# A change to a kernel

A Trainium2 kernel in raw Bass. Each change is traced through the code before it is run; then its result is given, and at the end why.

## The inputs

From the reference program:

~~~python
kernel_name = 'mk_adaln_ffn_d2_seqx_r2_8f540e'
~~~

The reference program's inputs, by name, type and shape:

~~~text
x: float32 [4, 1024, 1024]
fside_BxSxS_0: float32 [4, 1024, 1024]
cond_512: float32 [4, 256]
L0_cond_w: float32 [1024]
L0_cond_u: float32 [1024]
L0_ffn_weight: float32 [1024, 1024]
L0_ffn_scale_weight: float32 [1024]
L0_ffn_bias: float32 [1024]
L1_cond_w: float32 [1024]
L1_cond_u: float32 [1024]
L1_ffn_norm_w: float32 [1024]
L1_ffn_router_w: float32 [32, 1024]
L1_ffn_w1: float32 [32, 1024, 1024]
L1_ffn_w2: float32 [32, 512, 1024]
L1_ffn_sg: float32 [1024, 1024]
L1_ffn_su: float32 [1024, 1024]
L1_ffn_sd: float32 [1024, 1024]
~~~

## The kernel

This version passes the check below. Parts that the changes do not touch are left out, as marked.

~~~python
import concourse.bass as bass
from concourse import mybir
from contextlib import ExitStack
import numpy as np
BATCH, SEQ, CH, COND = 4, 1024, 1024, 256
EXPERTS, TOPK, INNER = 32, 4, 512
SHARED = 1024
P = 128
CB = CH // P
TOK = BATCH * SEQ
TT = TOK // P
BLOCKS = BATCH * CB
HALF = SEQ // 2
HT = HALF // P
HALVES = TOK // HALF
PIECE = CB * P
FILLS_PER_UNIT = 8
UNITS_PER_HALF = BLOCKS // HALVES
STEPS = FILLS_PER_UNIT * UNITS_PER_HALF
ROUTED_TILES = TOK * TOPK // P + EXPERTS
SLOT_TILES = ROUTED_TILES + 2
PUT_FILLS = 2
PUTS = 4
GROUPS = 6
GC = CB * 2 * INNER // 4
HC = GC // 2
PIECES = 10
SLOTS = 4
AHEAD = SLOTS - 1
def step_l(o):
    return 0 if o == 0 else 2 * o - 1
def step_d(o):
    return 2 * o + 2 if o < CB - 1 else 2 * CB - 1
def step_g(j):
    return 2 * CB + 2 * j
L_AT = {step_l(o): o for o in range(CB)}
FIRST_RANK = 2 * CB + 5
D_AT = {step_d(o): o for o in range(CB)}
def adaln_moe(nc, x_t, side_t, cond, w_all, u_all, lin_sb, norm_w, router_t, shared_w, expert_w, out):
    f32, f32r, bf16 = mybir.dt.float32, mybir.dt.float32r, mybir.dt.bfloat16
    i32, u32 = mybir.dt.int32, mybir.dt.uint32
    ALU, ACT, AX = mybir.AluOpType, mybir.ActivationFunctionType, mybir.AxisListType
    ds = bass.ds
    ratio_dram = nc.dram_tensor("ratio_dram", (BLOCKS * P, SEQ), f32).ap()
    gated_dram = nc.dram_tensor("gated_dram", (BLOCKS * P, SEQ), f32).ap()
    rows_dram = nc.dram_tensor("rows_dram", (TOK + P, CH), f32).ap()
    slots_dram = nc.dram_tensor("slots_dram", (SLOT_TILES * P, 4), i32).ap()
    split_dram = nc.dram_tensor("split_dram", (STEPS * 2 * P, PIECE), i32).ap()
    ctx = ExitStack()
    with ctx:
        def sb(name, cols, dt=f32):
            return ctx.enter_context(nc.sbuf_tensor(name, [P, cols], dt))
        def sem(name):
            return ctx.enter_context(nc.semaphore(name))
        OP = CB * HALF
        with nc.sbuf_tensor("plain", [P, 6 * OP + 2 * SLOTS * PIECE], f32) as plain:
            plain = plain[:, :]
        halves = sb("halves", 6 * OP + 2 * SLOTS * PIECE, f32r)
        chi, clo, zhi, zlo, ahi_s, alo_s = (halves[:, i * OP:(i + 1) * OP] for i in range(6))
        piece = [[halves[:, 6 * OP + (2 * i + j) * PIECE:6 * OP + (2 * i + j + 1) * PIECE] for j in range(2)]
                 for i in range(SLOTS)]
        piece_in = [[plain[:, 6 * OP + (2 * i + j) * PIECE:6 * OP + (2 * i + j + 1) * PIECE] for j in range(2)]
                    for i in range(SLOTS)]
        raw_w = [plain[:, 2 * OP + m * PIECE:2 * OP + (m + 1) * PIECE] for m in range(4)]
        split_w = [halves[:, 4 * OP + 2 * m * PIECE:4 * OP + 2 * (m + 1) * PIECE] for m in range(4)]
        split_part = lambda m, part: split_w[m].rearrange("p (j w c) -> p w j c", j=2, w=2)[:, part]
        C1 = [plain[:, 2 * OP + o * HALF:2 * OP + (o + 1) * HALF] for o in range(CB)]
        ZROWS = plain[:, 0:OP].rearrange("p (t c) -> p t c", t=HT)
        EW = GROUPS * GC
        whi, wlo = halves[:, 0:EW], halves[:, EW:2 * EW]
        xhi, xlo = halves[:, 2 * EW:2 * EW + 1024], halves[:, 2 * EW + 1024:2 * EW + 2048]
        ahi, alo = halves[:, 2 * EW + 2048:2 * EW + 2560], halves[:, 2 * EW + 2560:2 * EW + 3072]
        SCAN = 8 * SEQ
        part0 = SCAN + OP
        work = sb("work", part0 + 11 * HALF)
        K, X, EK, EKV, W, F, G, N = (work[:, i * SEQ:(i + 1) * SEQ] for i in range(8))
        RES = work[:, SCAN:part0]
        neg_ident = RES[:, 0:P]
        Z0, Z1, SQ, RS, OV, R, SG, XL0, XL1, RL0, RL1 = (work[:, part0 + i * HALF:part0 + (i + 1) * HALF] for i in range(11))
        XL, RL, Z, T = [XL0, XL1], [RL0, RL1], [Z0, Z1], SQ
        stage = work[:, 0:EW]
        hx = work[:, EW:EW + 1024]
        y = work[:, EW + 1024:EW + 2048]
        act = work[:, EW + 2048:EW + 2560]
        entry = work[:, part0 + 7 * HALF:part0 + 7 * HALF + TT * TOPK * 4].bitcast(i32)
        where = work[:, part0 + 8 * HALF:part0 + 8 * HALF + TT * TOPK].bitcast(i32)
        slots = work[:, part0 + 9 * HALF:part0 + 9 * HALF + 4 * SLOT_TILES].bitcast(i32)
        RESET, LG, CAND, INCL = K, X, EK, plain[:, OP:OP + SEQ]
        HOT = [EKV, W, F, G]
        chosen = N[:, 0:512].bitcast(bf16)
        small, rampf, rev, ramp128, ends = (N[:, 512 + i * 32:512 + (i + 1) * 32] for i in range(5))
        tops = N[:, 768:768 + TOPK * TT]
        EXP30 = float(np.exp(np.float32(30.0)))
        acc = sb("acc", TT * EXPERTS)
        GT = SLOT_TILES
        gains = acc[:, 0:GT]
        decay = sb("decay", 2 * BLOCKS)
        uu = sb("uu", 2 * BLOCKS)
        open_part, past, edge, cap, low = (sb(name, 2 * BLOCKS) for name in ("open_part", "past", "edge", "cap", "low"))
        edge_in = sb("edge_in", 2)
        ww = sb("ww", 2 * CB)
        lsb = sb("lsb", 2 * CB)
# ... lines 103 to 106 left out
        before = sb("before", P, bf16)
# ... lines 108 to 118 left out
        ps = [ctx.enter_context(nc.psum_tensor(f"ps{i}", [P, 1024], f32)) for i in range(4)]
        bank = lambda i: ps[i // 2][:, (i % 2) * 512:(i % 2) * 512 + 512]
        Z_BANK, OUT_BANK, SUM_BANK, LOGIT_BANK = (bank(i) for i in range(4, 8))
# ... lines 122 to 136 left out
        ONE_AHEAD = (
# ... lines 138 to 143 left out
        put_sem = [sem(f"put_out{i}") for i in range(PUTS)]
        puts_before = lambda q: 16 if q < PUT_FILLS else 0
        xl_sem = [sem(f"xl_in{i}") for i in range(2)]
        w_in = [sem(f"w_in{q}") for q in range(GROUPS)]
        block = ctx.enter_context(nc.Block())
        def apart(eng):
            eng.sem_inc(s["apart"], 1)
        def wait(eng, name, value):
            if not (isinstance(value, int) and value <= 0):
                eng.wait_ge(s[name], value)
        def arrived(h, k):
            return (h * (STEPS // SLOTS) + (k // SLOTS + 1)) * 16
        def cl_arrived(h, c):
            return (h * CB + (c // 2 + 1)) * 16
        def rl_arrived(h, o):
            return (h * CB + (CB // 2 + o // 2 + 1)) * 16
        def before_all(h):
            return isinstance(h, int) and h < 0
        def final(h, which=HALVES - 1):
            return isinstance(h, int) and h == which
        def number(step, first):
            return L_AT[step] if first and step < 2 * CB else step - CB
        def products(h, first):
            return [(i, number(i, first)) for i in range(STEPS) if not (first and i in D_AT)]
        def x_added(h, o, first):
            return h * STEPS + (number(step_l(o), first) + 1)
        def summed(h, o):
            return (h + 1) * STEPS + ((o if final(h) else step_d(o)) - CB + 1)
        def scaled_gate(h, j):
            return h * STEPS + (CB + 2 * j + 1)
        PREP = 2 + 3 * BATCH
        def half_rows(h, o):
            return ds((h // 2 * CB + o) * P, P), ds(h % 2 * HALF, HALF)
        def parts(q):
            n = HC if q < 4 else GC
            return [slice(at, at + n) for at in range(q * GC, (q + 1) * GC, n)]
        def expert_loop(eng, opening, head, tile, close):
            eng.wait_ge(s["gains_set"], 1)
# ... lines 182 to 187 left out
            with eng.Fori(1, EXPERTS) as e:
                first = eng.value_load(cuts[0:1, ds(e - 1, 1)], min_val=0, max_val=ROUTED_TILES - 2) + 2
                end = eng.value_load(cuts[0:1, ds(e, 1)], min_val=1, max_val=ROUTED_TILES - 2) + 2
                head(first, e)
                with eng.If(first + 1 < end):
                    with eng.Fori(first + 1, end) as g:
                        tile(g, e)
            close(eng.value_load(cuts[0:1, EXPERTS - 1:EXPERTS], min_val=1, max_val=ROUTED_TILES - 2) + 1)
        def with_halves(eng, unit, fill, tail, alone, weights=lambda: None):
# ... lines 197 to 199 left out
            def last_alone(i):
                fill(-1, STEPS - FILLS_PER_UNIT + i, first=False, prev=False, next_=True)
                alone(last, i)
                if i == FILLS_PER_UNIT - 1:
                    weights()
            unit(last, last_alone)
            for q in range(UNITS_PER_HALF):
                unit(2 * UNITS_PER_HALF + q, lambda i: fill(0, q * FILLS_PER_UNIT + i, first=True, prev=False, next_=True))
            with eng.Fori(1, HALVES - 2) as h:
                for q in range(UNITS_PER_HALF):
                    unit(h * UNITS_PER_HALF + (2 * UNITS_PER_HALF + q),
                         lambda i: fill(h, q * FILLS_PER_UNIT + i, first=False, prev=True, next_=True))
            for h in range(HALVES - 2, HALVES):
                for i in range(STEPS):
                    fill(h, i, first=False, prev=True, next_=h < HALVES - 1)
            tail()
        @block.sync
        def _(sp):
            for name in ONE_AHEAD:
                sp.sem_inc(s[name], 1)
            for done in split_sem:
                sp.sem_inc(done, 1)
            sp.sem_inc(s["split_pe"], 4)
            sp.sem_inc(s["split_lo"], 2)
            sp.dma_start(ww[:, :], w_all).then_inc(s["cond_in"], 16)
            sp.dma_start(work[:, 0:BATCH * COND], cond.to_broadcast([P, BATCH * COND])).then_inc(s["cond_in"], 16)
            for dst, src in ((uu, u_all), (lsb, lin_sb), (nrm, norm_w), (rw, router_t)):
                sp.dma_start(dst[:, :], src).then_inc(s["consts_in"], 16)
            def load_piece(h, k, step):
                for j in range(2):
                    wait(sp, "chunk" if j == 0 else "product", h * STEPS + (k - SLOTS + 1))
                    sp.dma_start(piece[k % SLOTS][j].bitcast(i32), split_dram[(2 * step + j) * P:(2 * step + j + 1) * P, :])\
                        .then_inc(piece_sem[k % SLOTS][j], 16)
            first_half = [(k, i) for i, k in products(0, True)]
            def next_piece(h, k, first, next_):
                ahead = k + AHEAD
                if ahead < STEPS - CB:
                    load_piece(h, ahead, dict(first_half)[ahead] if first else ahead + CB)
                else:
                    load_piece(h, ahead, ahead - (STEPS - CB) if next_ else step_d(ahead - (STEPS - CB)))
            def load_cl(h, c):
                rows, cols = half_rows(h, c)
                if c < 2:
                    wait(sp, "c1", (h - 1) * CB + (CB - 2 + c + 1))
                else:
                    wait(sp, "c_lo", h * CB + (c - 1))
                sp.wait_ge(s["gated_out"], ((h // 2) * CB + (c + 1)) * 16 + 1)
                sp.dma_start(RL[c % 2], gated_dram[rows, cols]).then_inc(rl_sem[c % 2], 16)
            def load_rl(h, o):
                rows, cols = half_rows(h, o)
                if o < 2:
                    sp.wait_ge(s["c_lo"], h * CB + (CB - 2 + o + 1))
                else:
                    sp.wait_ge(s["c1"], h * CB + (o - 1))
                if o == 0:
                    sp.wait_ge(s["ratio_out"], (h // 2 + 1) * CB * 16 + 1)
                sp.dma_start(RL[o % 2], ratio_dram[rows, cols]).then_inc(rl_sem[o % 2], 16)
            def load_xl(h, o):
                rows, cols = half_rows(h, o)
                wait(sp, "res", h * CB + (o - 1))
                sp.dma_start(XL[o % 2], x_t[rows, cols]).then_inc(xl_sem[o % 2], 16)
            def fill(h, i, first, prev, next_):
                if not before_all(h) and any(i == a for a, _ in products(h, first)):
                    next_piece(h, number(i, first), first, next_)
                if not before_all(h):
                    for o in range(CB):
                        if i == step_l(o):
                            load_xl(h, o)
                        if i == step_l(o):
                            load_rl(h, o)
                        if prev and i == step_d(o) + 3:
                            store_out(h - 1, o)
                    if i == 2 * CB + 2:
                        store_rows(h)
                if final(h, HALVES - 2) and i == 2:
                    store_zeros()
                if next_:
                    for c in range(CB):
                        if i == STEPS - CB + max(c - 1, 0):
                            load_cl(h + 1, c)
            def store_rows(h):
                sp.wait_ge(s["z_copy"], h * CB + CB)
                sp.dma_start(rows_dram[ds(h * HALF, HALF), :].rearrange("(t p) c -> p t c", p=P), ZROWS).then_inc(s["z_out"], 16)
            def store_zeros():
                sp.wait_ge(s["zero_set"], 1)
                sp.dma_start(rows_dram[TOK:TOK + P, :], K).then_inc(s["zero_out"], 16)
            def store_out(h, o):
                sp.wait_ge(s["o_copy"], h * CB + (o + 2))
                to = out[ds(h * HALF, HALF), o * P:(o + 1) * P].rearrange("(t p) c -> p t c", p=P)
                sp.dma_start(to, RS.rearrange("p (t c) -> p t c", c=P)).then_inc(s["o_out"], 16)
            def unit(u, fill):
                for i in range(FILLS_PER_UNIT):
                    fill(i)
            def tail():
                for o in range(CB):
                    if o + AHEAD < CB:
                        load_piece(HALVES, o + AHEAD - CB, step_d(o + AHEAD))
                    if o:
                        store_out(HALVES - 1, o - 1)
                store_out(HALVES - 1, CB - 1)
            def load_raw(u, m):
                sp.wait_ge(s["split_pe"], u * 4 + (m + 1))
                sp.dma_start(raw_w[m], shared_w[ds((u * 4 + m) * P, P), :]).then_inc(raw_sem[m], 16)
            def alone(u, i):
                if isinstance(u, int):
                    return
                if i == 4:
                    load_raw(u + 1, 0)
                    load_raw(u + 1, 1)
                if i == 7:
                    load_raw(u + 1, 2)
                    load_raw(u + 1, 3)
            def weights():
                for m in range(4):
                    sp.wait_ge(split_sem[m], 8 * 16 + 1)
                for k, i in first_half[:AHEAD]:
                    load_piece(0, k, i)
            sp.wait_ge(s["prep"], 1)
            sp.dma_start(K, side_t[0:P, :]).then_inc(s["k_in"], 16)
            sp.wait_ge(s["gated"], 1)
            sp.dma_start(X, x_t[0:P, :]).then_inc(s["x_in"], 16)
            for m in range(4):
                load_raw(0, m)
            with_halves(sp, unit, fill, tail, alone, weights)
            def load_weights(j):
                for q in range(GROUPS):
                    sp.wait_ge(s["w_lo"], (j - 1) * PIECES + (2 * q + 3 if q < 4 else q + 6))
                    sp.dma_start(stage[:, q * GC:(q + 1) * GC],
                                 expert_w[ds((j * GROUPS + q) * P, P), :]).then_inc(w_in[q], 16)
            sp.wait_ge(s["entry_ready"], 1)
            sp.wait_ge(s["read_out"], HALVES * STEPS)
            for q in range(GROUPS):
                sp.dma_start(stage[:, q * GC:(q + 1) * GC], expert_w[q * P:(q + 1) * P, :]).then_inc(w_in[q], 16)
            load_weights(1)
            for q in range(PUTS):
                sp.wait_ge(put_sem[q], 16 * (TT // PUTS * TOPK) + puts_before(q))
            sp.dma_start(slots.rearrange("p (t w) -> p t w", w=4),
                         slots_dram.rearrange("(t p) w -> p t w", p=P)).then_inc(s["slots_in"], 16)
            with sp.Fori(2, EXPERTS) as j:
                load_weights(j)
        @block.gpsimd
        def _(pool):
# ... lines 342 to 355 left out
            def gather_rows(g):
                pool.tensor_copy(row_idx[:, :], slots[:, ds(g * 4, 1)]).then_inc(s["row_idx_set"], 1)
                pool.wait_ge(s["row_idx_set"], g + 1)
                apart(pool)
                pool.indirect_dma_start(hx, None, rows_dram[:, :],
                                        bass.IndirectOffsetOnAxis(row_idx[:, :].bitcast(u32), 0)).then_inc(s["rows_in"], 16)
            def add_rows(g):
                pool.wait_ge(s["y_hi"], g + 2)
                pool.wait_ge(s["y_lo"], g + 2)
                pool.wait_ge(s["y_out"], 16 * (g + 1))
                pool.tensor_copy(add_idx[:, :], slots[:, ds(g * 4, 1)]).then_inc(s["add_idx_set"], 1)
                pool.wait_ge(s["add_idx_set"], g + 1)
                apart(pool)
                pool.indirect_dma_start(out[:, :], bass.IndirectOffsetOnAxis(add_idx[:, :].bitcast(u32), 0),
                                        y, None, compute_op=ALU.add).then_inc(s["y_out"], 16)
            def put_entries(t, par):
                idx, val = put_idx[:, par * TOPK:(par + 1) * TOPK], put_val[:, par * TOPK * 4:(par + 1) * TOPK * 4]
                done_before = t * (16 * TOPK) + puts_before(par)
                if not isinstance(done_before, int) or done_before:
                    pool.wait_ge(put_sem[par], done_before)
                t = t * PUTS + par
# ... lines 377 to 383 left out
            def empty_slots():
# ... lines 385 to 392 left out
                for q in range(PUT_FILLS):
                    n = SLOT_TILES // PUT_FILLS
                    pool.dma_start(slots_dram[q * n * P:(q + 1) * n * P, :].rearrange("(t p) w -> p t w", p=P),
                                   slots[:, 4 * q * n:4 * (q + 1) * n].rearrange("p (t w) -> p t w", w=4))\
                        .then_inc(put_sem[q], 16)
            def fill(h, i, first, prev, next_):
                if final(h) and i == FIRST_RANK + 1:
                    empty_slots()
                if final(h, HALVES - 2) and i == 2:
                    pool.wait_ge(s["zero_set"], 1)
                    pool.dma_start(out[TOK:TOK + P, :], K).then_inc(s["y_out"], 16)
            fill(HALVES - 2, 2, first=False, prev=True, next_=True)
            fill(HALVES - 1, FIRST_RANK + 1, first=False, prev=True, next_=False)
            pool.wait_ge(s["entry_ready"], 1)
            for q in range(PUT_FILLS):
# ... lines 408 to 431 left out
        def _(sc):
# ... lines 433 to 438 left out
            def sigmoid(place, src, steps, n, out_sem, bias=0.0):
                sc.activation(place, src, ACT.Exp, scale=-1.0, bias=bias).then_inc(s[steps], 1)
                sc.wait_ge(s[steps], n * 2 + 1)
                sc.activation(place, place, ACT.Ln, bias=ones[:, 0:1]).then_inc(s[steps], 1)
                sc.wait_ge(s[steps], n * 2 + 2)
                sc.activation(place, place, ACT.Exp, scale=-1.0).then_inc(s[out_sem], 1)
            def side_exp(u):
                sc.wait_ge(s["kc"], u + 1)
                sc.activation(EK, EK, ACT.Exp).then_inc(s["ek"], 1)
            def load_side(u):
                wait(sc, "wv_done", 2 * u)
                sc.dma_start(K, side_t[ds(u % BLOCKS * P, P), :]).then_inc(s["k_in"], 16)
            def load_x(u):
                sc.wait_ge(s["gated"], u + 1)
                sc.dma_start(X, x_t[ds(u % BLOCKS * P, P), :]).then_inc(s["x_in"], 16)
            def unit(u, fill):
                fill(0)
                def edges(l):
                    at = ds(u + l * BLOCKS, 1)
                    sc.wait_ge(s["h_fwd"], u * 2 + l + 1)
                    apart(sc)
                    sc.activation(edge_in[:, 0:1], F[:, SEQ - 1:SEQ], ACT.Copy, scale=edge[:, at]).then_inc(s["h_edge"], 1)
                    sc.wait_ge(s["nf"], u * 2 + l + 1)
                    apart(sc)
                    sc.activation(edge_in[:, 1:2], G[:, SEQ - 1:SEQ], ACT.Copy, scale=edge[:, at]).then_inc(s["n_edge"], 1)
                def euk(l):
                    if l == 0:
                        sc.wait_ge(s["ratio"], u + 1)
                    else:
                        sc.wait_ge(s["gated_raw"], u + 1)
                    apart(sc)
                    sc.activation(W, K, ACT.Exp, bias=uu[:, ds(u + l * BLOCKS, 1)]).then_inc(s["euk"], 1)
                def inverse(l):
                    sc.wait_ge(s["den"], u * 2 + l + 1)
                    if l == 0:
                        sc.wait_ge(s["ratio_out"], u * 16 + 1)
                    else:
                        sc.wait_ge(s["gated_out"], (u + 1) * 16 + 1)
                    sc.activation(N, F, ACT.Ln).then_inc(s["g_ln"], 1)
                    sc.wait_ge(s["g_ln"], u * 2 + l + 1)
                    sc.activation(N, N, ACT.Exp, scale=-1.0).then_inc(s["g_inv"], 1)
                edges(0)
                euk(0)
                sc.wait_ge(s["x_in"], (u + 1) * 16)
                sigmoid(X, X, "sig_steps", u, "sig_x")
                fill(1)
                fill(2)
                inverse(0)
                fill(3)
                sc.wait_ge(s["gated"], u + 2)
                sc.dma_start(gated_dram[ds(u * P, P), :], N).then_inc(s["gated_out"], 16)
                load_x(u + 1)
                fill(4)
                edges(1)
                euk(1)
                fill(5)
                fill(6)
                inverse(1)
                load_side(u + 1)
                fill(7)
                side_exp(u + 1)
                sc.wait_ge(s["ratio"], u + 2)
                sc.dma_start(ratio_dram[ds(u * P, P), :], N).then_inc(s["ratio_out"], 16)
            def split_raw_hi(u, m):
                sc.wait_ge(raw_sem[m], (u + 1) * 16)
                sc.wait_ge(split_sem[m], u * 16 + 1)
                sc.activation(split_part(m, 0), raw_w[m].rearrange("p (j c) -> p j c", j=2), ACT.Copy).then_inc(s["split_hi"], 1)
            def split_raw_lo(u, m):
                sc.wait_ge(s["split_pe"], u * 4 + (m + 5))
                sc.activation(split_part(m, 1), ps[m % 2][:, :].rearrange("p (j c) -> p j c", j=2), ACT.Copy)\
                    .then_inc(s["split_lo"], 1)
                sc.wait_ge(s["split_lo"], u * 4 + (m + 3))
                sc.dma_start(split_dram[ds((u * 4 + m) * (2 * P), 2 * P), :].rearrange("(j p) c -> p j c", p=P),
                             split_w[m].bitcast(i32).rearrange("p (j c) -> p j c", j=2)).then_inc(split_sem[m], 16)
            def alone(u, i):
                for m in range(4):
                    if i == 3 * (m // 2):
                        split_raw_hi(u, m)
                for m in range(4):
                    if i == 4 * (m // 2) + 1:
                        split_raw_lo(u, m)
            def silu(h, j):
                k = CB + 2 * j
                sc.wait_ge(s["product"], h * STEPS + (k + 1))
                wait(sc, "read_out", h * STEPS + k)
                sigmoid(SG, bank(k % 4), "silu_steps", h * CB + j, "silu_sig")
            def act_hi(h, j):
                sc.wait_ge(s["read_out"], scaled_gate(h, j) + 1)
                if j == 0:
                    wait(sc, "product", h * STEPS + CB)
                sc.activation(ahi_s[:, j * HALF:(j + 1) * HALF], OV, ACT.Copy).then_inc(s["a_hi_s"], 1)
            def out_copy(h, o):
                sc.wait_ge(s["o_tr"], h * CB + (o + 2))
                sc.wait_ge(s["o_out"], (h * CB + o) * 16 + 1)
                sc.activation(RS, OUT_BANK, ACT.Copy).then_inc(s["o_copy"], 1)
            def rows_copy(h, o):
                sc.wait_ge(s["z_tr"], h * CB + (o + 1))
                sc.activation(ZROWS[:, :, o * P:(o + 1) * P], Z_BANK.rearrange("p (t c) -> p t c", t=HT), ACT.Copy)\
                    .then_inc(s["z_copy"], 1)
            def fill(h, i, first, prev, next_):
                if prev and i == 0:
                    act_hi(h - 1, CB - 1)
                if not before_all(h):
                    for o in range(CB):
                        if prev and i == step_d(o) + 2:
                            out_copy(h - 1, o)
                        if i == step_l(o) + 2:
                            sc.wait_ge(s["c1"], h * CB + (o + 1))
                            wait(sc, "sums", h * CB + o)
                            sc.activation(SQ, C1[o], ACT.Square).then_inc(s["sq"], 1)
                    for o in range(CB):
                        if i == step_l(o) + 1:
                            sc.wait_ge(s["read_out"], x_added(h, o, first))
                            wait(sc, "c1", h * CB + o)
                            sigmoid(SG, XL[o % 2], "sig1_steps", h * CB + o, "sig1", bias=lsb_neg[:, o:o + 1])
                    if i == 2 * CB:
                        sc.wait_ge(s["mean"], h + 1)
                        sc.activation(R, SQ, ACT.Ln).then_inc(s["r_ln"], 1)
                        sc.wait_ge(s["r_ln"], h + 1)
                        sc.activation(R, R, ACT.Exp, scale=-0.5).then_inc(s["r_exp"], 1)
                        for o in range(CB):
                            sc.wait_ge(s["z"], h * CB + (o + 1))
                            sc.wait_ge(s["res"], h * CB + CB)
                            sc.activation(zhi[:, o * HALF:(o + 1) * HALF], Z[o % 2], ACT.Copy).then_inc(s["z_hi"], 1)
                            if o:
                                rows_copy(h, o - 1)
                        rows_copy(h, CB - 1)
                        sc.wait_ge(s["logits"], (h + 1) * CB)
                        sc.wait_ge(s["z_lo"], h * CB + (CB - 1))
                        sc.activation(Z0[0:EXPERTS, :], LOGIT_BANK[0:EXPERTS, :], ACT.Copy).then_inc(s["l_copy"], 1)
                    for j in range(CB):
                        if i == step_g(j) + 1:
                            silu(h, j)
                    for j in range(CB - 1):
                        if i == step_g(j) + 2:
                            act_hi(h, j)
                if next_:
                    for c in range(CB):
                        if i == STEPS - CB + c:
                            sc.wait_ge(rl_sem[c % 2], cl_arrived(h + 1, c))
                            if c == 0 and not before_all(h):
                                sc.wait_ge(s["z_out"], (h + 1) * 16)
                            sc.activation(chi[:, c * HALF:(c + 1) * HALF], RL[c % 2], ACT.Copy).then_inc(s["c_hi"], 1)
                if final(h) and i == FIRST_RANK:
                    sc.wait_ge(s["rt_mask"], 1)
                    sc.activation(tops, tops, ACT.Exp).then_inc(s["rt_act"], 1)
            def tail():
                act_hi(HALVES - 1, CB - 1)
                for o in range(CB):
                    if o:
                        out_copy(HALVES - 1, o - 1)
                out_copy(HALVES - 1, CB - 1)
            sc.wait_ge(s["consts_in"], 64)
            sc.wait_ge(s["masks"], 4)
            sc.activation(lsb_neg[:, :], lsb[:, CB:2 * CB], ACT.Copy, scale=-1.0).then_inc(s["prep_act"], 1)
            sc.wait_ge(s["prep_act"], 4)
            sc.preload_act_table_set("natural_log_exp_and_others")
            sc.wait_ge(s["prep"], PREP + 3)
            sc.activation(past[:, :], open_part[:, :], ACT.Ln).then_inc(s["prep_act"], 1)
            sc.wait_ge(s["prep"], PREP + 8)
            side_exp(0)
            with_halves(sc, unit, fill, tail, alone)
            sc.wait_ge(s["entry_ready"], 1)
            sc.wait_ge(s["product"], HALVES * STEPS)
            sc.wait_ge(s["a_lo_s"], HALVES * CB)
            def split_x(g, after=True):
                if after:
                    sc.wait_ge(s["w1_read"], (g - 1) * 4 + 5)
                sc.wait_ge(s["x_tr"], g + 1)
                sc.activation(xhi, ps_xt[:, :], ACT.Copy).then_inc(s["x_hi"], 1)
            def split_weights(j, q, g):
                sc.wait_ge(w_in[q], (j + 1) * 16)
                if g is not None:
                    sc.wait_ge(s["w1_read"] if q < 4 else s["w2_read"],
                               (g - 1) * 4 + (q + 2) if q < 4 else (g - 1) * 2 + (q - 2))
                for part in parts(q):
                    sc.activation(whi[:, part], stage[:, part], ACT.Copy).then_inc(s["w_hi"], 1)
            def silu(g, a):
                sc.wait_ge(s["w1_read"], g * 4 + 2 * a + 3)
                sc.wait_ge(s["a_tr"], g * 2 + 1)
                sc.activation(act[:, a * 256:a * 256 + 256], ps_h[:, a * 512:a * 512 + 256], ACT.Silu).then_inc(s["silu_done"], 1)
            def split_act(g, a):
                sc.wait_ge(s["a_tr"], g * 2 + a + 2)
                sc.activation(ahi[:, a * 256:a * 256 + 256], ps_at[a], ACT.Copy).then_inc(s["a_hi"], 1)
            def weigh(g):
                sc.wait_ge(s["w2_read"], g * 2 + 3)
                sc.wait_ge(s["y_out"], (g + 1) * 16)
                apart(sc)
                sc.activation(y[:, 0:512], ps_y[:, 0:512], ACT.Copy, scale=gains[:, ds(g, 1)]).then_inc(s["y_hi"], 1)
            def opening(g):
                silu(g, 0)
                split_x(g + 1)
                silu(g, 1)
            def tile(g, j):
                if not (isinstance(g, int) and g < 2):
                    weigh(g - 2)
                split_act(g - 1, 0)
                split_act(g - 1, 1)
                silu(g, 0)
                split_x(g + 1)
                silu(g, 1)
            def head(g, j):
                for q in range(4):
                    split_weights(j, q, g)
                tile(g, j)
                split_weights(j, 4, g)
                split_weights(j, 5, g)
            def close(g):
                weigh(g - 1)
                split_act(g, 0)
                split_act(g, 1)
                weigh(g)
# ... lines 651 to 655 left out
        def _(ve):
# ... lines 657 to 686 left out
            def clip(u):
                ve.wait_ge(s["k_in"], (u + 1) * 16)
                ve.tensor_scalar(EK, K, 30.0, None, ALU.min).then_inc(s["kc"], 1)
            def unit(u, fill):
# ... lines 691 to 694 left out
                for l in range(2):
# ... lines 696 to 729 left out
                    ve.scalar_tensor_tensor(N, G, neg_gain[:, ds(u, 1)], W, ALU.mult, ALU.mult)\
                        .then_inc(s["gated_raw"] if l == 0 else s["ratio"], 1)
                    if l == 0:
                        ve.wait_ge(s["gated_raw"], u + 1)
# ... lines 734 to 737 left out
            def done(instruction):
                steps[0] += 1
                instruction.then_inc(s["rt"], 1)
                ve.wait_ge(s["rt"], steps[0])
# ... lines 742 to 765 left out
            def rank_early(portion):
                if portion == 0:
# ... lines 768 to 776 left out
                    done(ve.memset(et(RESET)[:, :, 0:1], 0.0))
                elif portion % 2 == 0 and portion // 2 <= TOPK:
                    rank(0, TT - HT, [portion // 2 - 1])
            def rank_end():
                done(ve.tensor_copy(small, tops[:, 0:TT]))
                ve.tensor_tensor(tops3, tops3, small.rearrange("p (o t) -> p o t", o=1).to_broadcast([P, TOPK, TT]),
                                 ALU.subtract).then_inc(s["rt_mask"], 1)
                done(ve.tensor_tensor(CAND, HOT[0], HOT[1], ALU.add))
                done(ve.tensor_tensor(CAND, CAND, HOT[2], ALU.add))
                ve.tensor_tensor(chosen, CAND, HOT[3], ALU.add).then_inc(s["rt_mask"], 1)
            def write_entries():
                ve.wait_ge(s["ramp"], 2)
                ve.wait_ge(s["rt_act"], 1)
                done(ve.reduce_sum(small, tops.rearrange("p (k t) -> p t k", k=TOPK), axis=AX.X))
                done(ve.reciprocal(small, small))
                done(ve.tensor_tensor(entry4[:, :, :, 1], tops.rearrange("p (k t) -> p t k", k=TOPK),
                                      small.rearrange("p (t o) -> p t o", o=1).to_broadcast([P, TT, TOPK]), ALU.mult))
                done(ve.memset(entry4[:, :, :, 2:4], 0.0))
            def count_before():
                ve.wait_ge(s["rt_pe"], 1)
                ve.tensor_copy(et(LG), ps_cnt[:, :].rearrange("p (t e) -> p e t", e=EXPERTS)).then_inc(s["cnt_copy"], 1)
                ve.wait_ge(s["cnt_copy"], 1)
                done(ve.tensor_tensor_scan(INCL, RESET, LG, 0.0, ALU.mult, ALU.add))
                done(ve.tensor_tensor(LG, INCL, LG, ALU.subtract))
# ... lines 801 to 813 left out
            def place_start():
                ve.wait_ge(s["rt_pe"], 2)
                done(ve.tensor_tensor(te(CAND), te(ps_cnt[:, :]), by_te(LG), ALU.add))
                done(ve.tensor_tensor(te(CAND), te(CAND), per_e(small), ALU.add))
            def place_choice(k):
                done(ve.tensor_tensor(INCL, HOT[k], CAND, ALU.mult))
                done(ve.reduce_sum(small, te(INCL), axis=AX.X))
                done(ve.tensor_copy(where.rearrange("p (t k) -> p t k", k=TOPK)[:, :, k], small))
                if k == TOPK - 1:
                    ve.memset(small, 0.0).then_inc(s["entry_ready"], 1)
            def route():
                ve.wait_ge(s["l_acc"], HALVES)
                rank(TT - HT, TT, list(range(TOPK)))
                rank_end()
                write_entries()
                count_before()
                set_bounds()
                place_start()
                for k in range(TOPK):
                    place_choice(k)
            def await_product(h, k):
                ve.wait_ge(s["product"], h * STEPS + (k + 1))
            def gated_up(h, j):
                k = CB + 2 * j
                ve.wait_ge(s["silu_sig"], h * CB + (j + 1))
                if j == 0:
                    ve.wait_ge(s["r_set"], h + 1)
                ve.tensor_tensor(T, bank(k % 4), SG, ALU.mult).then_inc(s["read_out"], 1)
                ve.wait_ge(s["read_out"], scaled_gate(h, j))
                await_product(h, k + 1)
                wait(ve, "a_lo_s", h * CB + j)
                if j == 0:
                    ve.wait_ge(s["o_tr"], h * CB + 1)
                ve.tensor_tensor(OV, bank((k + 1) % 4), T, ALU.mult).then_inc(s["read_out"], 1)
            def split_act_lo(h, j):
                ve.wait_ge(s["a_hi_s"], h * CB + (j + 1))
                part = slice(j * HALF, (j + 1) * HALF)
                ve.tensor_tensor(alo_s[:, part], OV, ahi_s[:, part].bitcast(f32), ALU.subtract).then_inc(s["a_lo_s"], 1)
            def split_z_lo(h, o):
                ve.wait_ge(s["z_hi"], h * CB + (o + 1))
                part = slice(o * HALF, (o + 1) * HALF)
                ve.tensor_tensor(zlo[:, part], Z[o % 2], zhi[:, part].bitcast(f32), ALU.subtract).then_inc(s["z_lo"], 1)
            def split_c_lo(h, c):
                ve.wait_ge(s["c_hi"], h * CB + (c + 1))
                part = slice(c * HALF, (c + 1) * HALF)
                ve.tensor_tensor(clo[:, part], RL[c % 2], chi[:, part].bitcast(f32), ALU.subtract).then_inc(s["c_lo"], 1)
            def down(h, o, k, hk):
                await_product(hk, k)
                if o == 0:
                    ve.wait_ge(s["a_lo_s"], (h + 1) * CB)
                ve.wait_ge(s["o_tr"], h * CB + (o + 1))
                ve.wait_ge(s["res"], h * CB + (o + 1))
                ve.tensor_tensor(OV, bank(k % 4), RES[:, o * HALF:(o + 1) * HALF], ALU.add).then_inc(s["read_out"], 1)
            def normalize(h):
# ... lines 868 to 878 left out
                for o in range(CB):
                    if o < 2:
                        wait(ve, "l_tr", h)
                    else:
                        ve.wait_ge(s["z_lo"], h * CB + (o - 1))
                        ve.wait_ge(s["logits"], h * CB + (o - 1))
# ... lines 885 to 887 left out
                split_z_lo(h, CB - 1)
            def fill(h, i, first, prev, next_):
                if prev and i == 0:
                    gated_up(h - 1, CB - 1)
                if prev and i == 1:
                    split_act_lo(h - 1, CB - 1)
                if not before_all(h):
                    for o in range(CB):
                        if i == step_l(o) + 2:
                            ve.wait_ge(s["sig1"], h * CB + (o + 1))
                            ve.wait_ge(rl_sem[o % 2], rl_arrived(h, o))
                            ve.tensor_tensor(C1[o], SG, RL[o % 2], ALU.mult).then_inc(s["c1"], 1)
                        if prev and i == step_d(o) + 1:
                            down(h - 1, o, number(step_d(o), False), h)
                        if i == step_l(o) + 1:
                            k = number(step_l(o), first)
                            await_product(h, k)
                            ve.wait_ge(xl_sem[o % 2], (h * (CB // 2) + (o // 2 + 1)) * 16)
                            ve.scalar_tensor_tensor(XL[o % 2], bank(k % 4), lsb[:, o:o + 1], XL[o % 2], ALU.mult, ALU.add)\
                                .then_inc(s["read_out"], 1)
                    for o in range(CB):
                        part = slice(o * HALF, (o + 1) * HALF)
                        if i == step_d(o) + 1:
                            if prev:
                                ve.wait_ge(s["read_out"], summed(h - 1, o))
                            ve.wait_ge(s["c1"], h * CB + (o + 1))
# ... lines 914 to 926 left out
                if next_:
                    for c in range(CB):
                        if i == STEPS - CB + c:
                            split_c_lo(h + 1, c)
                if final(h, HALVES - 2) and i == 0:
                    ve.wait_ge(s["ek"], BLOCKS + 1)
                    ve.wait_ge(s["x_in"], 16 * (BLOCKS + 1))
                    ve.memset(K, 0.0).then_inc(s["zero_set"], 1)
                if final(h) and i == FIRST_RANK:
                    route()
                if final(h, HALVES - 2) and i >= FIRST_RANK:
                    rank_early(i - FIRST_RANK)
            def tail():
                gated_up(HALVES - 1, CB - 1)
                split_act_lo(HALVES - 1, CB - 1)
                for o in range(CB):
                    down(HALVES - 1, o, o - CB, HALVES)
# ... lines 944 to 946 left out
            def split_x(g):
                ve.wait_ge(s["x_hi"], g + 1)
                ve.tensor_tensor(xlo, ps_xt[:, :], xhi.bitcast(f32), ALU.subtract).then_inc(s["x_lo"], 1)
            def split_weights(j, q):
                for i, part in enumerate(parts(q)):
                    ve.wait_ge(s["w_hi"], j * PIECES + (2 * q + i + 1 if q < 4 else q + 5))
                    ve.tensor_tensor(wlo[:, part], stage[:, part], whi[:, part].bitcast(f32), ALU.subtract).then_inc(s["w_lo"], 1)
            def gate_up(g, a):
                ve.wait_ge(s["silu_done"], g * 2 + a + 1)
                part = act[:, a * 256:a * 256 + 256]
                ve.tensor_tensor(part, ps_h[:, a * 512 + 256:a * 512 + 512], part, ALU.mult).then_inc(s["act_done"], 1)
            def split_act(g, a):
                ve.wait_ge(s["a_hi"], g * 2 + a + 1)
                ve.tensor_tensor(alo[:, a * 256:a * 256 + 256], ps_at[a], ahi[:, a * 256:a * 256 + 256].bitcast(f32),
                                 ALU.subtract).then_inc(s["a_lo"], 1)
            def weigh(g):
                ve.wait_ge(s["w2_read"], g * 2 + 3)
                ve.wait_ge(s["y_out"], (g + 1) * 16)
                ve.tensor_scalar(y[:, 512:1024], ps_y[:, 512:1024], gains[:, ds(g, 1)], None, ALU.mult).then_inc(s["y_lo"], 1)
            def opening(g):
                gate_up(g, 0)
                split_x(g + 1)
                gate_up(g, 1)
            def tile(g, j):
                if not (isinstance(g, int) and g < 2):
                    weigh(g - 2)
                split_act(g - 1, 0)
                split_act(g - 1, 1)
                gate_up(g, 0)
                split_x(g + 1)
                gate_up(g, 1)
            def head(g, j):
                for q in range(4):
                    split_weights(j, q)
                tile(g, j)
                split_weights(j, 4)
                split_weights(j, 5)
            def close(g):
                weigh(g - 1)
                split_act(g, 0)
                split_act(g, 1)
                weigh(g)
# ... lines 989 to 996 left out
        def _(pe):
# ... lines 998 to 1003 left out
                    for j in range(2):
                        part = slice(j * HALF, (j + 1) * HALF)
                        pe.matmul(ps[m % 2][:, part], ident[:, :], raw_w[m][:, part], start=True, stop=False)
                        last = pe.matmul(ps[m % 2][:, part], neg_ident,
                                         split_w[m][:, 2 * j * HALF:(2 * j + 1) * HALF].bitcast(f32), start=False, stop=True)
                    last.then_inc(s["split_pe"], 1)
            pe.wait_ge(s["split_lo"], 2 * UNITS_PER_HALF * 4 + 2)
            def product(h, k, hi, lo, ready, at):
                wait(pe, "read_out", h * STEPS + (k - 3))
                for j in range(2):
                    pe.wait_ge(piece_sem[k % SLOTS][j], arrived(h, k))
                    chunk = piece[k % SLOTS][j]
                    for c in range(CB // 2 * j, CB // 2 * (j + 1)):
                        if ready:
                            pe.wait_ge(s[ready], at + (c + 1))
                        part = slice(c * HALF, (c + 1) * HALF)
                        col = c % (CB // 2) * P
                        w_hi, w_lo = chunk[:, col:col + P], chunk[:, HALF + col:HALF + col + P]
                        for w, op in ((w_hi, hi), (w_hi, lo), (w_lo, hi)):
                            last = pe.matmul(bank(k % 4), w, op[:, part],
                                             start=(c == 0 and w is w_hi and op is hi), stop=(c == CB - 1 and w is w_lo))
                    last.then_inc(s["chunk" if j == 0 else "product"], 1)
            def square_sums(h, o):
                pe.wait_ge(s["sq"], h * CB + (o + 1))
                if o == 0:
                    wait(pe, "mean", h)
                pe.matmul(SUM_BANK, ones[:, :], SQ, start=(o == 0), stop=(o == CB - 1)).then_inc(s["sums"], 1)
            def by_token(h, o):
                pe.wait_ge(s["z"], h * CB + (o + 1))
                wait(pe, "z_copy", h * CB + o)
                if o == 0:
                    wait(pe, "l_acc", h)
                    wait(pe, "l_copy", h)
                for t in range(HT):
                    last = pe.transpose(Z_BANK[:, t * P:(t + 1) * P], Z[o % 2][:, t * P:(t + 1) * P], ident[:, :])
                last.then_inc(s["z_tr"], 1)
                pe.matmul(LOGIT_BANK[0:EXPERTS, :], rw[:, o * EXPERTS:(o + 1) * EXPERTS], Z[o % 2], start=(o == 0), stop=(o == CB - 1))\
                    .then_inc(s["logits"], 1)
            def logits_by_token(h):
                pe.wait_ge(s["l_copy"], h + 1)
                pe.wait_ge(s["z_copy"], h * CB + CB)
                for t in range(HT):
                    last = pe.transpose(Z_BANK[:, t * P:(t + 1) * P], Z0[:, t * P:(t + 1) * P], ident[:, :])
                last.then_inc(s["l_tr"], 1)
            def out_by_token(h, o):
                pe.wait_ge(s["read_out"], summed(h, o))
                pe.wait_ge(s["o_copy"], h * CB + (o + 1))
                for t in range(HT):
                    last = pe.transpose(OUT_BANK[:, t * P:(t + 1) * P], OV[:, t * P:(t + 1) * P], ident[:, :])
                last.then_inc(s["o_tr"], 1)
            def count_chosen(before_each):
                if before_each:
                    pe.wait_ge(s["cnt_copy"], 1)
                else:
                    pe.wait_ge(s["rt_mask"], 2)
                for h in range(2):
                    last = pe.matmul(ps_cnt[:, h * 512:h * 512 + 512], (before if before_each else allb)[:, :],
                                     chosen[:, h * 512:h * 512 + 512], start=True, stop=True)
                last.then_inc(s["rt_pe"], 1)
            def half(h, first):
                ks = dict(products(h, first))
                for i in range(STEPS):
                    if i in ks:
                        if i >= 2 * CB:
                            product(h, ks[i], zhi, zlo, "z_lo" if i == 2 * CB else None, h * CB)
                        elif i in L_AT:
                            product(h, ks[i], chi, clo, "c_lo" if i == 0 else None, h * CB)
                        else:
                            product(h, ks[i], ahi_s, alo_s, "a_lo_s" if D_AT[i] == 0 else None, (h - 1) * CB)
                    for o in range(CB):
                        if i == step_l(o) + 2:
                            square_sums(h, o)
                        if not first and i == step_d(o) + 1:
                            out_by_token(h - 1, o)
                    if i == 2 * CB - 1:
                        for o in range(CB):
                            by_token(h, o)
                    if i == 2 * CB:
                        logits_by_token(h)
                    if final(h) and i == FIRST_RANK:
                        count_chosen(False)
                        count_chosen(True)
            half(0, True)
            with pe.Fori(1, HALVES - 1) as h:
                half(h, False)
            half(HALVES - 1, False)
            for o in range(CB):
                product(HALVES, o - CB, ahi_s, alo_s, "a_lo_s" if o == 0 else None, (HALVES - 1) * CB)
                if o:
                    out_by_token(HALVES - 1, o - 1)
            out_by_token(HALVES - 1, CB - 1)
            def transpose_x(g):
                pe.wait_ge(s["rows_in"], (g + 1) * 16)
                pe.wait_ge(s["x_lo"], g + 1)
                for c in range(CB):
                    last = pe.transpose(ps_xt[:, c * P:(c + 1) * P], hx[:, c * P:(c + 1) * P], ident[:, :])
                last.then_inc(s["x_tr"], 1)
            def transpose_act(g, a):
                pe.wait_ge(s["act_done"], g * 2 + a + 2)
                wait(pe, "a_lo", (g - 1) * 2 + a + 1)
                for i in range(2):
                    at = a * 256 + i * P
                    last = pe.transpose(ps_at[a][:, i * P:(i + 1) * P], act[:, at:at + P], ident[:, :])
                last.then_inc(s["a_tr"], 1)
            def first_product(j, q):
                a, kh = q // 2, q % 2
                for k in range(4):
                    if k % 2 == 0:
                        pe.wait_ge(s["w_lo"], j * PIECES + (2 * q + k // 2 + 2))
                    xk = kh * 4 + k
                    rhs = slice(q * GC + k * 512, q * GC + k * 512 + 512)
                    for xp, wp in ((xhi, whi), (xhi, wlo), (xlo, whi)):
                        last = pe.matmul(ps_h[:, a * 512:a * 512 + 512], xp[:, xk * P:(xk + 1) * P], wp[:, rhs],
                                         start=(xk == 0 and xp is xhi and wp is whi), stop=(xk == 7 and xp is xlo))
                last.then_inc(s["w1_read"], 1)
            def second_product(g, j):
                pe.wait_ge(s["y_lo"], g + 1)
                pe.wait_ge(s["y_hi"], g + 1)
                for q in range(2):
                    pe.wait_ge(s["w_lo"], j * PIECES + (q + 10))
                    pe.wait_ge(s["a_lo"], g * 2 + q + 1)
                    for k in range(2):
                        for ap_, wp in ((ahi, whi), (ahi, wlo), (alo, whi)):
                            for h in range(2):
                                rhs = (4 + q) * GC + k * 1024 + h * 512
                                last = pe.matmul(ps_y[:, h * 512:h * 512 + 512], ap_[:, (q * 2 + k) * P:(q * 2 + k + 1) * P],
                                                 wp[:, rhs:rhs + 512], start=(q == 0 and k == 0 and ap_ is ahi and wp is whi),
                                                 stop=(q == 1 and k == 1 and ap_ is alo))
                    last.then_inc(s["w2_read"], 1)
            def opening(g):
                pe.wait_ge(s["x_lo"], g + 2)
                first_product(0, 0)
                first_product(0, 1)
                transpose_x(g + 1)
                first_product(0, 2)
                first_product(0, 3)
            def step(g, j, before):
                pe.wait_ge(s["x_lo"], g + 2)
                pe.wait_ge(s["act_done"], g * 2 + 1)
                first_product(j, 0)
                transpose_act(g - 1, 0)
                transpose_act(g - 1, 1)
                first_product(j, 1)
                transpose_x(g + 1)
                first_product(j, 2)
                first_product(j, 3)
                second_product(g - 1, before)
            def tile(g, j):
                step(g, j, j)
            def head(g, j):
                step(g, j, j - 1)
            def close(g):
                transpose_act(g, 0)
                transpose_act(g, 1)
                second_product(g, EXPERTS - 1)
            transpose_x(0)
            expert_loop(pe, opening, head, tile, close)
def kernel(x, fside_BxSxS_0, cond_512, L0_cond_w, L0_cond_u, L0_ffn_weight, L0_ffn_scale_weight, L0_ffn_bias,
# ... lines 1162 to 1173 left out
    for o in range(CB):
        steps[step_l(o)], steps[step_d(o)], steps[step_g(o)], steps[step_g(o) + 1] = lin[o], down[o], gate[o], up[o]
    shared_w = np.stack([steps[i] for i in range(STEPS)]).reshape(STEPS * P, PIECE)
    expert_w = np.concatenate([w1, w2], 1).reshape(-1, GC)
    arrays = {
# ... lines 1179 to 1182 left out
        "u_all": np.concatenate([np.tile(by_partition(u), (1, BATCH)) for u in (L0_cond_u, L1_cond_u)], 1),
# ... lines 1184 to 1191 left out
    ins = [nc.dram_tensor(k, v.shape, mybir.dt.from_np(v.dtype), kind="ExternalInput").ap() for k, v in arrays.items()]
    out = nc.dram_tensor("out", (TOK + P, CH), mybir.dt.float32, kind="ExternalOutput").ap()
    adaln_moe(nc, *ins, out)
    r = run_bass_kernel_spmd(nc, [arrays], core_ids=[0])
    return r.results[0]["out"][:TOK].reshape(BATCH, SEQ, CH)
~~~

## The check

Each version is built for the chip and then run in the instruction-level simulator with its race detector on. The run must end, and the outputs must be finite and agree with the reference within bounds. A version can fail by a data race, a semaphore race, a deadlock, NaN or inf, wrong values, a read of memory that it has not written, or a refusal by the build. The simulator fills memory that was never written with NaN and refuses most reads of bytes that still belong to an earlier tile.

## Change 1, to the kernel above

~~~diff
--- before.py
+++ after.py
@@ -29,6 +29,8 @@
 AHEAD = SLOTS - 1
 def step_l(o):
     return 0 if o == 0 else 2 * o - 1
+def square_step(o):
+    return step_l(o) + 3 if o < CB - 1 else 2 * CB - 1
 def step_d(o):
     return 2 * o + 2 if o < CB - 1 else 2 * CB - 1
 def step_g(j):
@@ -267,7 +269,7 @@
                             load_xl(h, o)
                         if i == step_l(o):
                             load_rl(h, o)
-                        if prev and i == step_d(o) + 3:
+                        if prev and i == step_d(o) + 4:
                             store_out(h - 1, o)
                     if i == 2 * CB + 2:
                         store_rows(h)
@@ -540,9 +542,9 @@
                     act_hi(h - 1, CB - 1)
                 if not before_all(h):
                     for o in range(CB):
-                        if prev and i == step_d(o) + 2:
+                        if prev and i == step_d(o) + 3:
                             out_copy(h - 1, o)
-                        if i == step_l(o) + 2:
+                        if i == square_step(o):
                             sc.wait_ge(s["c1"], h * CB + (o + 1))
                             wait(sc, "sums", h * CB + o)
                             sc.activation(SQ, C1[o], ACT.Square).then_inc(s["sq"], 1)
@@ -1071,9 +1073,9 @@
                         else:
                             product(h, ks[i], ahi_s, alo_s, "a_lo_s" if D_AT[i] == 0 else None, (h - 1) * CB)
                     for o in range(CB):
-                        if i == step_l(o) + 2:
+                        if i == square_step(o):
                             square_sums(h, o)
-                        if not first and i == step_d(o) + 1:
+                        if not first and i == step_d(o) + (2 if o < CB - 2 else 1):
                             out_by_token(h - 1, o)
                     if i == 2 * CB - 1:
                         for o in range(CB):
~~~

### Trace

1. The hunks, in order.
 - New `square_step(o)`: a step index, no memory.
 - SP `store_out` moves from `step_d(o)+3` to `+4`: RS to `out`, `o_copy`, `o_out`.
 - ScalarE `out_copy` moves from `+2` to `+3`: OUT_BANK to RS. The Square moves to `square_step(o)`: C1, SQ, `sq`, `sums`.
 - TensorE `square_sums` moves likewise: SUM_BANK. `out_by_token` moves to `+2` for o<6 and stays at `+1` for o=6,7: OV, OUT_BANK, `o_tr`.

2. Numbers, with CB=8 and STEPS=32.
 - step_l = 0,1,3,5,7,9,11,13 and step_d = 2,4,...,14,15.
 - Squares: 3,4,6,8,10,12,14,15 (before: 2,3,5,...,15).
 - out_by_token: 4,6,8,10,12,14,15,16.
 - out_copy: 5,7,...,17,18. store_out: 6,8,...,18,19.
 Every o occurs once and in rising order, so the cumulative counts keep their meaning.

3. Can SQ or C1 be changed before its later read? Each `C1[o]` has its own columns. Its aliased zhi is written only in ScalarE's step 16, after `mean` and `res`, and square 7 is still at 15. The Square rewrites SQ only after `wait(sc, "sums", h * CB + o)`, and TensorE reads it after `sq`. At the next half T shares SQ, but the first Square still waits for `c1`, issued after VectorE's `gated_up(h - 1, CB - 1)`. These waits moved with their instructions.

4. Can OV be overwritten before the later transpose? `down(o)` waits `o_tr >= h*8+o+1`. With the initial one, that means transposes 0..o-1 are complete. `down(1)` at VectorE step 5 therefore needs the transpose at TensorE step 4. `gated_up(h,0)` waits `o_tr >= h*8+1`, all eight of the previous half. OV is protected.

5. OUT_BANK and RS: the transpose waits `o_copy`, the copy waits `o_tr` and `o_out`, and the store waits `o_copy >= h*8+o+2`. For o=0 of h-1=0 these are 1, 2, 1 and 2. The chain is complete, and no engines meet in the bank.

6. Middle trip, for a cycle. TensorE step 6: product, `out_by_token(1)`, then `square_sums(2)`. The transpose needs `down(1)` (VectorE 5) and `out_copy(0)` (ScalarE 5). The square needs `c1` of VectorE 5. VectorE 7 needs that transpose, which precedes `square_sums(2)`. SP: `load_xl(o)` at 2o-1 reaches back through res(o-2), transpose o-3 at TensorE 2o-2 and copy o-4 at ScalarE 2o-3 to store o-5 at SP 2o-4, already issued. No cycle.

7. Does the end of the down products close against `by_token`, which fills TensorE step 15 and waits for z? VectorE 16 does `down(7)`, needing `out_by_token(6)`. A uniform +2 would put it behind `by_token`; the exception keeps it at 15, before. It needs `out_copy(5)`, which at ScalarE 15 precedes square 7 in the o loop, and store 4 at SP 14. `square_sums(7)` also precedes `by_token`. Closed.

8. TensorE 16: product, `out_by_token(7)`, `logits_by_token`. The transpose needs `o_copy >= (h-1)*8+8`, so `out_copy(6)`, now at ScalarE 17 instead of 16. ScalarE's step-16 block waits `mean`, `r_ln`, `z`, `res`, `z_tr`, `logits`, `z_lo`, none of them from TensorE 16. `out_copy(6)` needs store 5 at SP 16, whose piece load needs only products through step 15. Then SP 18 stores 6, ScalarE 18 copies 7, SP 19 stores 7. SP 18's piece wait needs product 17, which needs only ScalarE 17. No printed cycle.

9. One longer edge remains. Between `fill(0)` and `fill(1)` ScalarE runs `edges(0)`, which waits on VectorE's scan. So `l_tr` now depends on ScalarE's fill 17, beyond that scan. If VectorE waited for `l_tr` inside fill 16, ahead of its scan, a cycle would result. The place of that wait and VectorE's unit order are left out. The printed `l_tr` wait in normalize is `wait(ve, "l_tr", h)`, the previous half. `gated_up(h,0)` waits on `silu_sig` from ScalarE 17 anyway, so it gains no later fill dependence.

10. First half and tail: half 0 has no down work, and its squares wait only on c1 and sums. The tail's calls are unchanged. At the last half `out_copy(7)` is at 18, ahead of silu(1) at 19 and the counting at 21.

11. No new operand or space appears. The riskiest access is the delayed OV transpose, closed by `ve.wait_ge(s["o_tr"], h * CB + (o + 1))`. The residual risk is a deadlock through the unprinted logit accumulation. The printed lines forecast a pass.

Verdict before the run: it passes the check (chance of passing: 80 in 100).

### Result

The version passed the check. It also gave the right result on a Trainium2 chip.

## Why change 1 passed

A near version deadlocked:

~~~text
DeadlockException: Deadlock detected!
simulate(): machine quiescent with 7 timeline(s) still parked — deadlock:
  Core 0: DVE waits for PE, PE waits for DVE.
  The program has branches, so an instruction said to be still to come may never run.
  Core 0: DVE is stuck at I-5143 (EventSemaphore, just before kernel.py:868): o_tr (Sem163) is 7 and must be >= 8. PE I-7539 (Matmult, kernel.py:1054) adds 1 on each pass of its loop, and PE is stuck in that loop at I-7907; 23 more instructions would add to it.
[cut]
~~~

From that version to this one:

~~~diff
--- before.py
+++ after.py
@@ -1076,5 +1076,5 @@
                         if i == square_step(o):
                             square_sums(h, o)
-                        if not first and i == step_d(o) + 2:
+                        if not first and i == step_d(o) + (2 if o < CB - 2 else 1):
                             out_by_token(h - 1, o)
                     if i == 2 * CB - 1:
~~~

The riskiest place is the end of the down products. TensorE runs `by_token` for all eight `o` when `i == 2 * CB - 1`, which is 15, and each waits for `z`. VectorE issues `down(h - 1, 7, ...)` at step 16, and it waits `ve.wait_ge(s["o_tr"], h * CB + (o + 1))`: the initial one plus transposes 0 to 6. `out_by_token(h - 1, 6)` must therefore precede `by_token`. The line `step_d(o) + (2 if o < CB - 2 else 1)` puts it at 14+1 = 15, in the `o` loop ahead of `by_token`.

The near version used `+ 2` for every `o`, giving 16. Its message fits: `o_tr (Sem163) is 7 and must be >= 8`, which is one plus transposes 0 to 5, with the wait just before the add in `down`. VectorE never reaches the work that gives TensorE its `z`. That TensorE's stop at I-7907 is the `z` wait in `by_token` is likely: its line is cut, and most of `normalize` is not printed.

The deciding rule comes from the code: each engine takes its waits in program order, so the transpose that frees OV must precede a TensorE wait for later VectorE work. The message confirms it. The passing run and the chip result agree.

The trace in hindsight. The forecast was right. Step 7 decided it: it named the uniform `+ 2`, which "would put it behind `by_token`", and the order at step 15 that avoids this. The recounted schedules hold: transposes at 4, 6, 8, 10, 12, 14, 15, 16 and copies at 5, 7, ..., 17, 18. Step 9 rested on left-out lines: VectorE's unit order and the accumulation of the logits. Step 6 also leaned on the unprinted place of the `res` increments. The result settles both doubts about a deadlock, for the simulator and for the chip run.

To carry over. When a consumer that frees a shared buffer is moved later in one engine's unrolled step schedule, recount its last trips against any block on that engine that waits for the producer's later work. The last trips matter most where the step spacing shrinks, as from 14 to 15 here.
